# A change to a kernel

A Trainium2 kernel in Tile for eight cores. Each change is traced through the code before it is run; then its result is given, and at the end why.

## The inputs

From the reference program:

~~~python
kernel_name = 'mk_vit_tower_d2_tok_img512_r4_68f498'
~~~

The reference program's inputs, by name, type and shape, before any split over the cores:

~~~text
x: bfloat16 [64, 3, 64, 64]
L0_tok_W: bfloat16 [128, 768]
L0_tok_b: bfloat16 [128]
L0_attn_W_in: bfloat16 [512, 128]
L0_attn_b_in: bfloat16 [512]
L0_attn_W_out: bfloat16 [128, 256]
L0_attn_b_out: bfloat16 [128]
L0_ffn_Wg: bfloat16 [128, 8]
L0_ffn_W1: bfloat16 [8, 128, 128]
L0_ffn_b1: bfloat16 [8, 128]
L0_ffn_W2: bfloat16 [8, 128, 128]
L0_ffn_b2: bfloat16 [8, 128]
L0_ffn_gamma: bfloat16 [8, 128]
L0_ffn_beta: bfloat16 [8, 128]
L1_attn_Wq: bfloat16 [8, 128, 128]
L1_attn_bq: bfloat16 [8, 128]
L1_attn_Wk: bfloat16 [8, 128, 128]
L1_attn_bk: bfloat16 [8, 128]
L1_attn_Wv: bfloat16 [8, 128, 128]
L1_attn_bv: bfloat16 [8, 128]
L1_attn_Wo: bfloat16 [1024, 128]
L1_ffn_gate_w: bfloat16 [8, 128]
L1_ffn_biases: bfloat16 [8]
L1_ffn_w1: bfloat16 [8, 128, 256]
L1_ffn_w3: bfloat16 [8, 128, 256]
L1_ffn_w2: bfloat16 [8, 256, 128]
L1_ffn_sw1: bfloat16 [128, 256]
L1_ffn_sw3: bfloat16 [128, 256]
L1_ffn_sw2: bfloat16 [256, 128]
~~~

## The kernel

This version passes the check below.

~~~python
import math
import concourse.bass as bass
import concourse.tile as tile
from concourse import mybir
BF = mybir.dt.bfloat16
F32 = mybir.dt.float32
ALU = mybir.AluOpType
ACT = mybir.ActivationFunctionType
AX = mybir.AxisListType
PS = bass.MemoryType.PSUM
CORES = ("core_a", "core_b", "hbm")
def input_shard_spec():
    return {
        "x": (CORES, None, None, None),
        "L1_attn_Wq": (CORES, None, None),
        "L1_attn_bq": (CORES, None),
        "L1_attn_Wk": (CORES, None, None),
        "L1_attn_bk": (CORES, None),
        "L1_attn_Wv": (CORES, None, None),
        "L1_attn_bv": (CORES, None),
        "L1_attn_Wo": (CORES, None),
    }
def kernel(tc, ins, outs):
    nc = tc.nc
    ins = {k: v[tuple(slice(None) for _ in v.shape)] for k, v in ins.items()}
    outs = [v[tuple(slice(None) for _ in v.shape)] for v in outs]
    class InOrder:
        def __init__(self, eng):
            self.eng = eng
        def __getattr__(self, name):
            f = getattr(self.eng, name)
            def call(*a, **k):
                r = f(*a, **k)
                return tc.keep_in_program_order(r) if hasattr(r, "ins") else r
            return call
    PE, DVE, SC, GP = InOrder(nc.tensor), InOrder(nc.vector), InOrder(nc.scalar), InOrder(nc.gpsimd)
    from contextlib import ExitStack
    with ExitStack() as es:
        wp = es.enter_context(tc.tile_pool(name="wp", bufs=1))
        sp = es.enter_context(tc.tile_pool(name="sp", bufs=2))
        pres = es.enter_context(tc.tile_pool(name="pres", bufs=1, space=PS))
        ptp = es.enter_context(tc.tile_pool(name="ptp", bufs=2, space=PS))
        pa = es.enter_context(tc.tile_pool(name="pa", bufs=4, space=PS))
        def W(shape, dt, name):
            return wp.tile(shape, dt, name=name)
        MM = lambda out, lhsT, rhs, start=False, stop=False: PE.matmul(
            out, lhsT, rhs, start=start, stop=stop, skip_group_check=True)
        x96 = W([96, 1024], BF, "x96")
        xs = ins["x"].rearrange("b c (i p) w -> (b c i) (p w)", p=16)
        for hh, q in ((0, nc.sync), (1, nc.scalar)):
            q.dma_start(x96[:, hh * 512:(hh + 1) * 512], xs[:, hh * 512:(hh + 1) * 512])
        SC.preload_act_table_set("natural_log_exp_and_others")
        tokW = W([128, 768], BF, "tokW")
        nc.sync.dma_start(tokW[:], ins["L0_tok_W"])
        Win = W([128, 4, 128], BF, "Win")
        nc.sync.dma_start(Win[:], ins["L0_attn_W_in"].rearrange("(c p) d -> p c d", p=128))
        tokb = W([1, 128], BF, "tokb")
        nc.sync.dma_start(tokb[:], ins["L0_tok_b"].unsqueeze(0))
        bin_ = W([1, 512], BF, "bin_")
        nc.sync.dma_start(bin_[:], ins["L0_attn_b_in"].unsqueeze(0))
        Wout = W([128, 256], BF, "Wout")
        nc.sync.dma_start(Wout[:], ins["L0_attn_W_out"])
        bout = W([1, 128], BF, "bout")
        nc.sync.dma_start(bout[:], ins["L0_attn_b_out"].unsqueeze(0))
        qkv = {}
        for n in ("Wq", "Wk", "Wv"):
            t = W([128, 128], BF, n)
            nc.sync.dma_start(t[:], ins["L1_attn_" + n][0])
            qkv[n] = t
        Wo = W([128, 128], BF, "Wo")
        nc.sync.dma_start(Wo[:], ins["L1_attn_Wo"])
        Wg = W([128, 8], BF, "Wg")
        nc.sync.dma_start(Wg[:], ins["L0_ffn_Wg"])
        W1 = W([128, 8, 128], BF, "W1")
        nc.sync.dma_start(W1[:], ins["L0_ffn_W1"].rearrange("e d h -> d e h"))
        W2 = W([128, 8, 128], BF, "W2")
        nc.sync.dma_start(W2[:], ins["L0_ffn_W2"].rearrange("e h d -> h e d"))
        w1 = W([128, 9, 256], BF, "w1")
        nc.sync.dma_start(w1[:, 8, :], ins["L1_ffn_sw1"])
        nc.sync.dma_start(w1[:, 0:8, :], ins["L1_ffn_w1"].rearrange("e d h -> d e h"))
        w3 = W([128, 9, 256], BF, "w3")
        nc.sync.dma_start(w3[:, 8, :], ins["L1_ffn_sw3"])
        nc.sync.dma_start(w3[:, 0:8, :], ins["L1_ffn_w3"].rearrange("e d h -> d e h"))
        w2 = W([128, 9, 2, 128], BF, "w2")
        nc.sync.dma_start(w2[:, 8], ins["L1_ffn_sw2"].rearrange("(h c) d -> h c d", c=2))
        nc.sync.dma_start(w2[:, 0:8], ins["L1_ffn_w2"].rearrange("e (h c) d -> h e c d", c=2))
        def ident(t):
            GP.memset(t[:], 0.0)
            GP.affine_select(out=t[:], in_=t[:], compare_op=ALU.not_equal, fill=1.0, base=0,
                             pattern=[[-1, 128]], channel_multiplier=1)
        idb = W([128, 128], BF, "idb")
        ident(idb)
        idf = W([128, 128], F32, "idf")
        ident(idf)
        zt = W([128, 512], BF, "zt")
        DVE.memset(zt[:], 0.0)
        junk = pres.tile([128, 512], F32, name="junk")
        def warm(n, w=512):
            for _ in range(n):
                MM(junk[:, 0:w], zt[:, 0:128], zt[:, 0:w], start=True, stop=True)
        warm(4)
        warm(1, 320)
        ones = W([1, 256], BF, "ones")
        DVE.memset(ones[:], 1.0)
        nq = W([128, 1], F32, "nq")
        DVE.memset(nq[:], -0.25)
        bqv = W([1, 256], BF, "bqv")
        GP.dma_start(bqv[:, 0:128], ins["L1_attn_bq"])
        GP.dma_start(bqv[:, 128:256], ins["L1_attn_bv"])
        oh = W([8, 8, 128], BF, "oh")
        GP.memset(oh[:], 0.0)
        GP.affine_select(out=oh[:], in_=oh[:], compare_op=ALU.not_equal, fill=1.0, base=0,
                         pattern=[[-1, 8], [0, 128]], channel_multiplier=1)
        b1 = W([8, 128], BF, "b1")
        GP.dma_start(b1[:], ins["L0_ffn_b1"])
        b2 = W([1, 8, 128], BF, "b2")
        GP.dma_start(b2[:], ins["L0_ffn_b2"].unsqueeze(0))
        gam = W([8, 128], BF, "gam")
        GP.dma_start(gam[:], ins["L0_ffn_gamma"])
        bet = W([8, 128], BF, "bet")
        GP.dma_start(bet[:], ins["L0_ffn_beta"])
        gw = W([8, 128], BF, "gw")
        GP.dma_start(gw[:], ins["L1_ffn_gate_w"])
        gbias = W([1, 8], BF, "gbias")
        GP.dma_start(gbias[:], ins["L1_ffn_biases"].unsqueeze(0))
        def transp(srcs, pool=ptp, tag="tp"):
            pt = pool.tile([128, len(srcs), 128], BF, name="pt", tag=tag)
            for i, s in enumerate(srcs):
                PE.transpose(pt[:, i, 0:s.shape[0]], s, idb[0:s.shape[0], 0:s.shape[0]])
            return pt
        xr = W([96, 2, 4, 8, 16], BF, "xr")
        xT = W([128, 2, 3, 128], BF, "xT")
        WT = W([128, 6, 128], BF, "WT")
        xv = x96[:].rearrange("p (h y j z) -> p h j y z", h=2, y=8, j=4)
        res = pres.tile([128, 128], F32, name="res")
        px = []
        for hh in range(2):
            DVE.tensor_copy(xr[:, hh], xv[:, hh])
            px.append(pa.tile([128, 4, 96], BF, name="px", tag="a"))
            for j in range(4):
                PE.transpose(px[hh][:, j, :], xr[:, hh, j].rearrange("p y z -> p (y z)"), idb[0:96, 0:96])
        for hh in range(2):
            d = xT[:, hh].rearrange("p c (b i j) -> p c b i j", b=8, i=4)
            SC.copy(d, px[hh][:].rearrange("p j (b c i) -> p c b i j", b=8, c=3))
        pt = [transp([tokW[:, i * 128:(i + 1) * 128] for i in (3 * h, 3 * h + 1, 3 * h + 2)]) for h in range(2)]
        DVE.tensor_copy(WT[:, 0:3], pt[0][:])
        DVE.tensor_copy(WT[:, 3:6], pt[1][:])
        pwin = transp([Win[:, i, :] for i in range(4)], pa, "a")
        MM(res[:], ones[:, 0:128], tokb[:], start=True)
        for k in range(6):
            MM(res[:], xT[:, k % 2, k // 2, :], WT[:, k, :], stop=(k == 5))
        bin2 = W([1, 512], BF, "bin2")
        DVE.tensor_scalar(bin2[:, 0:256], bin_[:, 0:256], 2.0, None, ALU.mult)
        WinT = W([128, 4, 128], BF, "WinT")
        SC.mul(WinT[:, 0:2], pwin[:, 0:2], 2.0)
        SC.copy(WinT[:, 2:4], pwin[:, 2:4])
        pto = transp([Wout[:, i * 128:(i + 1) * 128] for i in range(2)], pa, "a")
        pqkv = transp([qkv["Wq"][:], qkv["Wk"][:], qkv["Wv"][:]])
        pb = pa.tile([128, 2, 2], BF, name="pb", tag="a")
        PE.transpose(pb[:, 0, 0:1], bqv[:, 0:128], idb[0:1, 0:1])
        PE.transpose(pb[:, 1, 0:1], bqv[:, 128:256], idb[0:1, 0:1])
        RT = 1e5 ** 0.5
        def rsqrt(out, var, bias=0.0):
            l = sp.tile([128, 1], F32, name="lnv")
            SC.activation(l[:], var, ACT.Ln, scale=1e5, bias=1.0)
            SC.activation(out, l[:], ACT.Exp, scale=-0.5, bias=bias)
        def diags(out, col):
            GP.affine_select(out=out[:], in_=col.unsqueeze(2).broadcast_to([128, 8, 128]), compare_op=ALU.is_equal,
                             fill=0.0, base=0, pattern=[[0, 8], [-1, 128]], channel_multiplier=1)
        def layernorm(n, src, want_lo=True):
            st = sp.tile([128, 6], F32, name="st" + n)
            DVE.bn_stats(st[:], src)
            mv = sp.tile([128, 2], F32, name="mv" + n)
            DVE.bn_aggr(mv[:], st[:])
            rs = sp.tile([128, 1], F32, name="rs" + n)
            rsqrt(rs[:], mv[:, 1:2])
            xc = sp.tile([128, 128], F32, name="xc" + n)
            DVE.tensor_scalar(xc[:], src, mv[:, 0:1], RT, ALU.subtract, ALU.mult)
            xh = sp.tile([128, 128], F32, name="xh" + n)
            DVE.tensor_scalar(xh[:], xc[:], rs[:], None, ALU.mult)
            pt = ptp.tile([128, 128], F32, name="ptx", tag="tp")
            PE.transpose(pt[:], xh[:], idf[:])
            hi = sp.tile([128, 128], BF, name="hi" + n)
            DVE.tensor_copy(hi[:], pt[:])
            lo = None
            if want_lo:
                lo = sp.tile([128, 128], BF, name="lo" + n)
                DVE.tensor_sub(lo[:], pt[:], hi[:])
            return hi, lo
        pg = pa.tile([128, 256], F32, name="pg", tag="a")
        ph = pa.tile([128, 256], F32, name="ph", tag="a")
        for c in (2, 3, 0, 1):
            o = (ph if c < 2 else pg)[:, (c % 2) * 128:(c % 2 + 1) * 128]
            MM(o, (bin2 if c < 2 else bin_)[:, c * 128:(c + 1) * 128], ones[:, 0:128], start=(c % 2 == 0))
        MM(ph[:], ones[:, 0:128], ones[:])
        warm(2)
        hi, lo = layernorm("1", res[:])
        SC.preload_act_table_set("exp_and_others")
        WoutT = W([128, 2, 128], F32, "WoutT")
        SC.mul(WoutT[:], pto[:], 0.25)
        for t in (hi, lo):
            for c in range(4):
                o = (ph if c < 2 else pg)[:, (c % 2) * 128:(c % 2 + 1) * 128]
                MM(o, WinT[:, c, :], t[:], stop=(t is lo))
        MM(res[:], ones[:, 0:128], bout[:])
        qkvT = W([128, 3, 128], BF, "qkvT")
        DVE.tensor_copy(qkvT[:], pqkv[:])
        bT = W([128, 2, 1], BF, "bT")
        DVE.tensor_copy(bT[:], pb[:, :, 0:1])
        pAM = pa.tile([128, 258], F32, name="pAM", tag="a")
        MM(pAM[:, 0:128], qkvT[:, 0, :], qkvT[:, 1, :], start=True)
        MM(pAM[:, 128:129], qkvT[:, 1, :], bT[:, 0, :], start=True)
        MM(pAM[:, 129:257], qkvT[:, 2, :], Wo[:], start=True)
        MM(pAM[:, 257:258], Wo[:], bT[:, 1, :], start=True, stop=True)
        th = sp.tile([128, 256], F32, name="th")
        SC.activation(th[:], ph[:], ACT.Tanh, scale=0.25, bias=nq[:])
        tg = sp.tile([128, 256], F32, name="tg")
        SC.activation(tg[:], pg[:], ACT.Tanh, scale=0.5)
        ga = sp.tile([128, 256], F32, name="ga")
        SC.activation(ga[:], tg[:], ACT.Copy, scale=-0.5, bias=0.5)
        GP.memset(ga[:, 0:256:16], 0.0)
        mineA = W([128, 258], BF, "mineA")
        SC.mul(mineA[:, 0:129], pAM[:, 0:129], 128.0 ** -0.5)
        SC.copy(mineA[:, 129:258], pAM[:, 129:258])
        SC.preload_act_table_set("natural_log_exp_and_others")
        pH = [pa.tile([128, 4, 128], F32, name="pH", tag="a") for _ in range(2)]
        u = sp.tile([128, 256], F32, name="u")
        gb = sp.tile([128, 256], F32, name="gb")
        H = [sp.tile([128, 128], F32, name="H%d" % c) for c in range(2)]
        sl = [slice(0, 128), slice(128, 256)]
        for c in range(2):
            DVE.scalar_tensor_tensor(u[:, sl[c]], th[:, sl[c]], 1.0, ph[:, sl[c]], ALU.add, ALU.max)
        for c in range(2):
            DVE.scalar_tensor_tensor(gb[:, sl[c]], tg[:, sl[c]], 1.0, u[:, sl[c]], ALU.add, ALU.mult)
        for i in range(2):
            MM(pH[i][:], b1[:], oh[:, 4 * i:4 * i + 4, :], start=True)
        warm(4)
        for c in range(2):
            DVE.tensor_tensor_scan(H[c][:], ga[:, sl[c]], gb[:, sl[c]], 0.0, ALU.mult, ALU.add)
            MM(res[:], H[c][:], WoutT[:, c, :], stop=(c == 1))
        bmask = W([128, 8, 16], BF, "bmask")
        GP.memset(bmask[:], 1.0)
        GP.affine_select(out=bmask[:], in_=bmask[:], compare_op=ALU.is_ge, fill=0.0, base=0,
                         pattern=[[-16, 8], [0, 16]], channel_multiplier=1)
        GP.affine_select(out=bmask[:], in_=bmask[:], compare_op=ALU.is_ge, fill=0.0, base=15,
                         pattern=[[16, 8], [0, 16]], channel_multiplier=-1)
        allA = W([128, 8, 258], BF, "allA")
        with tc.collective(replica_groups=[list(range(8))], shared_outs=[allA[:]], sems=1) as cc:
            (recv,) = cc.sems
            cc.remote_dma_broadcast_einops(allA[:], mineA[:], remote_sem=recv, repeat="R p f -> S p R f")
            cc.wait_inc(recv, 16, acquire=[allA[:]])
        pY = [pa.tile([128, 4, 128], F32, name="pY", tag="a") for _ in range(2)]
        for i in range(2):
            MM(pY[i][:], ones[:, 0:128], b2[:, 4 * i:4 * i + 4, :], start=True)
        warm(3)
        hi, lo = layernorm("2", res[:])
        pl = ptp.tile([128, 8], F32, name="pl", tag="tp")
        for e in range(8):
            MM(pH[e // 4][:, e % 4, :], W1[:, e, :], hi[:], stop=True)
            if e == 1:
                MM(pl[:], hi[:], Wg[:], start=True)
            if e == 3:
                MM(pl[:], lo[:], Wg[:], stop=True)
        hT = [W([128, 4, 128], BF, "hT%d" % i) for i in range(2)]
        for i in range(2):
            SC.activation(hT[i][:], pH[i][:], ACT.Relu)
        lg = sp.tile([128, 8], F32, name="lg")
        DVE.tensor_copy(lg[:], pl[:])
        mx = sp.tile([128, 8], F32, name="mx")
        DVE.max(mx[:], lg[:])
        o = [sp.tile([128, 8], BF, name="o%d" % k) for k in range(2)]
        for k in range(2):
            DVE.tensor_tensor(o[k][:], lg[:], mx[:, k:k + 1].broadcast_to([128, 8]), ALU.is_equal)
        o1f = sp.tile([128, 8], F32, name="o1f")
        DVE.tensor_tensor(o1f[:], lg[:], mx[:, 1:2].broadcast_to([128, 8]), ALU.is_equal)
        dm = sp.tile([128, 1], F32, name="dm")
        DVE.tensor_sub(dm[:], mx[:, 1:2], mx[:, 0:1])
        od = [W([128, 8, 128], BF, "od%d" % k) for k in range(2)]
        diags(od[0], o[0][:])
        def od1(e):
            DVE.tensor_scalar(od[1][:, e, :], idb[:], o1f[:, e:e + 1], None, ALU.mult)
        for e in range(4):
            od1(e)
        for e in range(8):
            MM(pY[e // 4][:, e % 4], hT[e // 4][:, e % 4], W2[:, e, :], stop=True)
        pn = ptp.tile([8, 2, 128], BF, name="pn", tag="tp")
        for k in range(2):
            PE.transpose(pn[:, k, :], o[k][:], idb[:])
        warm(3)
        ed = sp.tile([128, 1], F32, name="ed")
        SC.activation(ed[:], dm[:], ACT.Exp)
        ls = sp.tile([128, 1], F32, name="ls")
        SC.activation(ls[:], ed[:], ACT.Ln, bias=1.0)
        YE = [W([128, 4, 128], BF, "YE%d" % i) for i in range(2)]
        SC.copy(YE[0][:], pY[0][:])
        lng = sp.tile([128, 2], F32, name="lng")
        LR = 0.5 * math.log(1e5)
        DVE.tensor_scalar(lng[:, 0:1], ls[:], -1.0, LR, ALU.mult, ALU.add)
        DVE.tensor_scalar(lng[:, 1:2], dm[:], ls[:], LR, ALU.subtract, ALU.add)
        for e in range(4, 7):
            od1(e)
        g = sp.tile([128, 2], F32, name="g")
        SC.activation(g[:], lng[:], ACT.Exp)
        SC.copy(YE[1][:], pY[1][:])
        od1(7)
        oT = sp.tile([8, 2, 128], BF, name="oT")
        DVE.tensor_copy(oT[:], pn[:])
        c0 = sp.tile([128, 8], F32, name="c0")
        DVE.tensor_scalar(c0[:], o[0][:], g[:, 0:1], None, ALU.mult)
        oc = sp.tile([128, 8], BF, name="oc")
        DVE.scalar_tensor_tensor(oc[:], o[1][:], g[:, 1:2], c0[:], ALU.mult, ALU.add)
        py = [pa.tile([128, 128], F32, name="py", tag="a") for _ in range(2)]
        for e in range(8):
            MM(py[0][:], od[0][:, e, :], YE[e // 4][:, e % 4], start=(e == 0), stop=(e == 7))
        pGB = ptp.tile([128, 2, 128], F32, name="pGB", tag="tp")
        for k in range(2):
            MM(pGB[:, k, :], oT[:, k, :], gam[:], start=(k == 0), stop=(k == 1))
        GB = sp.tile([128, 2, 128], F32, name="GB")
        SC.copy(GB[:], pGB[:])
        pc = ptp.tile([8, 128], BF, name="pc", tag="tp")
        PE.transpose(pc[:], oc[:], idb[:])
        oTc = sp.tile([8, 128], BF, name="oTc")
        SC.mul(oTc[:], pc[:], 1.0 / RT)
        pgw = ptp.tile([128, 8], BF, name="pgw", tag="tp")
        PE.transpose(pgw[:], gw[:], idb[0:8, 0:8])
        gwT = W([128, 8], BF, "gwT")
        SC.copy(gwT[:], pgw[:])
        for e in range(8):
            MM(py[1][:], od[1][:, e, :], YE[e // 4][:, e % 4], start=(e == 0), stop=(e == 7))
            if e == 5:
                MM(res[:], oTc[:], bet[:])
        w = [sp.tile([128, 128], F32, name="w2k") for _ in range(2)]
        mv = [sp.tile([128, 2], F32, name="mv2k") for _ in range(2)]
        a2 = [sp.tile([128, 1], F32, name="a2k") for _ in range(2)]
        def slot_stats(k):
            st = sp.tile([128, 6], F32, name="st2k")
            DVE.bn_stats(st[:], py[k][:])
            DVE.bn_aggr(mv[k][:], st[:])
            rsqrt(a2[k][:], mv[k][:, 1:2], lng[:, k:k + 1])
        def slot_w(k):
            DVE.scalar_tensor_tensor(w[k][:], py[k][:], mv[k][:, 0:1], GB[:, k, :], ALU.subtract, ALU.mult)
        slot_stats(0)
        kbm = W([128, 8], BF, "kbm")
        DVE.tensor_copy(kbm[:], allA[:, :, 128])
        slot_w(0)
        mbs = sp.tile([128, 1], F32, name="mbs")
        DVE.reduce_sum(mbs[:], allA[:, :, 257], AX.X)
        mbd = sp.tile([128, 128], BF, name="mbd")
        DVE.tensor_copy(mbd[:], mbs[:].broadcast_to([128, 128]))
        slot_stats(1)
        slot_w(1)
        hA = sp.tile([128, 128], F32, name="hA")
        DVE.scalar_tensor_tensor(hA[:], w[0][:], a2[0][:], res[:], ALU.mult, ALU.add)
        h2 = sp.tile([128, 128], F32, name="h2")
        DVE.scalar_tensor_tensor(h2[:], w[1][:], a2[1][:], hA[:], ALU.mult, ALU.add)
        pk = ptp.tile([8, 128], BF, name="pk", tag="tp")
        PE.transpose(pk[:], kbm[:], idb[:])
        kbr = W([8, 128], BF, "kbr")
        SC.copy(kbr[:], pk[:])
        pG = [pa.tile([128, 2, 128], F32, name="pG", tag="a") for _ in range(4)]
        for i in range(4):
            MM(pG[i][:], kbr[:], oh[:, 2 * i:2 * i + 2, :], start=True)
        warm(3)
        MM(res[:], idf[:], h2[:], start=True)
        MM(res[:], mbd[:], idb[:])
        warm(3)
        hi, _ = layernorm("3", h2[:], want_lo=False)
        GT = W([128, 8, 8, 16], BF, "GT")
        for i in range(8):
            MM(pG[i // 2][:, i % 2, :], allA[:, i, 0:128], hi[:], stop=True)
        for i in range(4):
            d = GT[:, :, i * 2:(i + 1) * 2, :].rearrange("p b h q -> p h b q")
            (SC.copy if i % 2 == 0 else DVE.tensor_copy)(d, pG[i][:].rearrange("p h (b q) -> p h b q", b=8))
        Vm = W([128, 8, 128], BF, "Vm")
        pS = ptp.tile([128, 8, 16], F32, name="pS", tag="tp")
        for b in range(8):
            MM(pS[:, b, :], GT[:, b].rearrange("p h q -> p (h q)"), hi[:, b * 16:(b + 1) * 16], start=True, stop=True)
        pV = [pa.tile([128, 4, 128], F32, name="pV", tag="a") for _ in range(2)]
        for hf in range(2):
            MM(pV[hf][:], hi[:], allA[:, hf * 4:(hf + 1) * 4, 129:257], start=True, stop=True)
        warm(4)
        m8 = sp.tile([128, 8], F32, name="m8")
        DVE.reduce_max(m8[:], pS[:], AX.X)
        Sm = sp.tile([128, 8, 16], F32, name="Sm")
        DVE.tensor_sub(Sm[:], pS[:], m8[:].unsqueeze(2).broadcast_to([128, 8, 16]))
        Ex = sp.tile([128, 8, 16], F32, name="Ex")
        SC.activation(Ex[:], Sm[:], ACT.Exp)
        for hf in range(2):
            SC.copy(Vm[:, hf * 4:(hf + 1) * 4, :], pV[hf][:])
        s8 = sp.tile([128, 8], F32, name="s8")
        DVE.reduce_sum(s8[:], Ex[:], AX.X)
        r8 = sp.tile([128, 8], F32, name="r8")
        DVE.reciprocal(r8[:], s8[:])
        P = sp.tile([128, 8, 16], BF, name="P")
        DVE.tensor_mul(P[:], Ex[:], r8[:].unsqueeze(2).broadcast_to([128, 8, 16]))
        pT = ptp.tile([128, 8, 16], BF, name="pT", tag="tp")
        PE.transpose(pT[:].rearrange("p h q -> p (h q)"), P[:].rearrange("p b k -> p (b k)"), idb[:])
        PT = [W([128, 4, 8, 16], BF, "PT%d" % i) for i in range(2)]
        for i in range(2):
            DVE.tensor_mul(PT[i][:], pT[:, 4 * i:4 * i + 4, :].unsqueeze(2).broadcast_to([128, 4, 8, 16]),
                           bmask[:].unsqueeze(1).broadcast_to([128, 4, 8, 16]))
        for h in range(8):
            MM(res[:], PT[h // 4][:, h % 4].rearrange("p b q -> p (b q)"), Vm[:, h, :], stop=(h == 7))
        warm(5)
        hi, lo = layernorm("4", res[:])
        SC.preload_act_table_set("silu_and_others")
        dg = W([128, 8, 128], BF, "dg")
        EX = [[8], [0, 1], [2, 3], [4, 5], [6, 7]]
        U, V, S, HH, PY, Y = {}, {}, {}, {}, {}, {}
        def up(q):
            n = len(EX[q])
            t = pa.tile([128, 2, 2, 128], F32, name="pu", tag="a")
            U[q] = t[:, 0:n]
            if q == 0:
                V[q] = t[:, 1:2]
            else:
                t = pa.tile([128, 2, 2, 128], F32, name="pv", tag="a")
                V[q] = t[:]
            for wt, po in ((w1, U[q]), (w3, V[q])):
                for i, e in enumerate(EX[q]):
                    for c in range(2):
                        MM(po[:, i, c, :], wt[:, e, c:256:2], hi[:], start=True, stop=True)
        def silu(q):
            S[q] = sp.tile([128, 2, 2, 128], BF, name="su")
            SC.activation(S[q][:, 0:len(EX[q])], U[q], ACT.Silu)
        def gate(q):
            n = len(EX[q])
            HH[q] = sp.tile([128, 2, 2, 128], BF, name="hh")
            DVE.tensor_mul(HH[q][:, 0:n], S[q][:, 0:n], V[q])
        def down(q):
            if q:
                PY[q] = ptp.tile([128, 2, 128], F32, name="pyq", tag="tp")
            for i, e in enumerate(EX[q]):
                for c in range(2):
                    if q == 0:
                        MM(res[:], HH[q][:, i, c, :], w2[:, e, c, :], stop=(c == 1))
                    else:
                        MM(PY[q][:, i, :], HH[q][:, i, c, :], w2[:, e, c, :], start=(c == 0), stop=(c == 1))
        def out(q):
            for i, e in enumerate(EX[q]):
                MM(res[:], dg[:, e, :], Y[q][:, i, :])
        def evac(q, f):
            Y[q] = W([128, 2, 128], BF, "Y%d" % q)
            f(Y[q][:], PY[q][:])
        def tiny(n, w=1, dt=F32):
            return sp.tile([128, w], dt, name=n)
        up(1)
        silu(1)
        pl = ptp.tile([128, 16], F32, name="pl4", tag="tp")
        MM(pl[:, 8:16], ones[:, 0:128], gbias[:], start=True)
        for t in (hi, lo):
            MM(pl[:, 8:16], t[:], gwT[:], stop=(t is lo))
        MM(pl[:, 0:8], hi[:], gwT[:], start=True)
        MM(pl[:, 0:8], lo[:], gwT[:], stop=True)
        lg = tiny("lg4", 16)
        up(2)
        silu(2)
        gate(1)
        DVE.tensor_copy(lg[:], pl[:])
        mx = tiny("mx4", 8)
        DVE.max(mx[:], lg[:, 0:8])
        mb = tiny("mb4", 8)
        DVE.max(mb[:], lg[:, 8:16])
        t2 = tiny("t2", 2)
        SC.activation(t2[:], mx[:, 0:2], ACT.Tanh, scale=0.5)
        down(1)
        up(3)
        silu(3)
        o4 = sp.tile([128, 2, 8], F32, name="o4")
        DVE.tensor_tensor(o4[:], lg[:, 8:16].unsqueeze(1).broadcast_to([128, 2, 8]),
                          mb[:, 0:2].unsqueeze(2).broadcast_to([128, 2, 8]), ALU.is_equal)
        gate(2)
        tp = tiny("tp2", 2)
        DVE.tensor_scalar(tp[:], t2[:], 1.0, 1e-20, ALU.add, ALU.max)
        ct = sp.tile([128, 2, 8], F32, name="ct")
        DVE.tensor_mul(ct[:], o4[:], tp[:].unsqueeze(2).broadcast_to([128, 2, 8]))
        sm = tiny("sm")
        DVE.tensor_add(sm[:], tp[:, 0:1], tp[:, 1:2])
        cu = tiny("cu", 8)
        DVE.tensor_add(cu[:], ct[:, 0, :], ct[:, 1, :])
        rc = tiny("rc")
        DVE.reciprocal(rc[:], sm[:])
        evac(1, SC.copy)
        down(2)
        up(4)
        silu(4)
        gate(3)
        cw = tiny("cw", 8, BF)
        DVE.tensor_scalar(cw[:], cu[:], rc[:], None, ALU.mult)
        diags(dg, cw[:])
        evac(2, SC.copy)
        down(3)
        up(0)
        silu(0)
        gate(4)
        evac(3, SC.copy)
        gate(0)
        down(4)
        out(1)
        out(2)
        evac(4, SC.copy)
        out(3)
        out(4)
        down(0)
        fin = W([128, 128], BF, "fin")
        SC.copy(fin[:], res[:])
        every = W([64, 8, 2, 128], BF, "every")
        with tc.collective(replica_groups=[list(range(8))], shared_outs=[every[:]], sems=1) as cc:
            (recv,) = cc.sems
            cc.remote_dma_broadcast_einops(every[:], fin[:], remote_sem=recv, repeat="R (q s) f -> S q R s f", sizes={"s": 2})
            cc.wait_inc(recv, 16, acquire=[every[:]])
        nc.sync.dma_start(outs[0].rearrange("b n d -> (b n) d").rearrange("(r p s) d -> p r s d", p=64, s=2), every[:])
~~~

## The check

Each version is built for the chip and then run in the instruction-level simulator with its race detector on. The run must end, and the outputs must be finite and agree with the reference within bounds. A version can fail by a data race, a semaphore race, a deadlock, NaN or inf, wrong values, a read of memory that it has not written, or a refusal by the build. The simulator fills memory that was never written with NaN and refuses most reads of bytes that still belong to an earlier tile. Tile gives a tile its slot at its first write; tiles of one tag take their slots in the order in which the code first writes them, while other ready work may be reordered; a deadlock over slots is found when the kernel is built. The race detector takes semaphore waits and drains, with what follows from them, as order. Queue order serves between TensorE's matmuls and transposes, except in the row-tile case below; on another engine it does not order a compute instruction's write after an earlier compute instruction's read, whatever the distance. It also counts as data races, when nothing orders them, two engines on one PSUM bank and 32-partition quadrant, reads included; two matmuls from different row tiles of one tiling mode into one bank and quadrant; and two Pool instructions in which different Q7 cores both read or both write the same 16 partitions, the cores being counted from each operand's start partition. A wait on an engine's compute instruction covers its earlier compute instructions. Most reads of SBUF or PSUM bytes last written under another tensor's name are refused, padding included.

## Change 1, to the kernel above

~~~diff
--- before.py
+++ after.py
@@ -47,15 +47,14 @@
             out, lhsT, rhs, start=start, stop=stop, skip_group_check=True)
         x96 = W([96, 1024], BF, "x96")
         xs = ins["x"].rearrange("b c (i p) w -> (b c i) (p w)", p=16)
-        for hh, q in ((0, nc.sync), (1, nc.scalar)):
-            q.dma_start(x96[:, hh * 512:(hh + 1) * 512], xs[:, hh * 512:(hh + 1) * 512])
+        nc.sync.dma_start(x96[:], xs)
+        tokW = W([128, 768], BF, "tokW")
+        nc.scalar.dma_start(tokW[:], ins["L0_tok_W"])
         SC.preload_act_table_set("natural_log_exp_and_others")
-        tokW = W([128, 768], BF, "tokW")
-        nc.sync.dma_start(tokW[:], ins["L0_tok_W"])
+        tokb = W([1, 128], BF, "tokb")
+        nc.sync.dma_start(tokb[:], ins["L0_tok_b"].unsqueeze(0))
         Win = W([128, 4, 128], BF, "Win")
         nc.sync.dma_start(Win[:], ins["L0_attn_W_in"].rearrange("(c p) d -> p c d", p=128))
-        tokb = W([1, 128], BF, "tokb")
-        nc.sync.dma_start(tokb[:], ins["L0_tok_b"].unsqueeze(0))
         bin_ = W([1, 512], BF, "bin_")
         nc.sync.dma_start(bin_[:], ins["L0_attn_b_in"].unsqueeze(0))
         Wout = W([128, 256], BF, "Wout")
@@ -78,12 +77,6 @@
         w1 = W([128, 9, 256], BF, "w1")
         nc.sync.dma_start(w1[:, 8, :], ins["L1_ffn_sw1"])
         nc.sync.dma_start(w1[:, 0:8, :], ins["L1_ffn_w1"].rearrange("e d h -> d e h"))
-        w3 = W([128, 9, 256], BF, "w3")
-        nc.sync.dma_start(w3[:, 8, :], ins["L1_ffn_sw3"])
-        nc.sync.dma_start(w3[:, 0:8, :], ins["L1_ffn_w3"].rearrange("e d h -> d e h"))
-        w2 = W([128, 9, 2, 128], BF, "w2")
-        nc.sync.dma_start(w2[:, 8], ins["L1_ffn_sw2"].rearrange("(h c) d -> h c d", c=2))
-        nc.sync.dma_start(w2[:, 0:8], ins["L1_ffn_w2"].rearrange("e (h c) d -> h e c d", c=2))
         def ident(t):
             GP.memset(t[:], 0.0)
             GP.affine_select(out=t[:], in_=t[:], compare_op=ALU.not_equal, fill=1.0, base=0,
@@ -104,6 +97,8 @@
         DVE.memset(ones[:], 1.0)
         nq = W([128, 1], F32, "nq")
         DVE.memset(nq[:], -0.25)
+        ga = W([128, 256], F32, "ga")
+        DVE.memset(ga[:], 0.0)
         bqv = W([1, 256], BF, "bqv")
         GP.dma_start(bqv[:, 0:128], ins["L1_attn_bq"])
         GP.dma_start(bqv[:, 128:256], ins["L1_attn_bv"])
@@ -145,8 +140,8 @@
         pt = [transp([tokW[:, i * 128:(i + 1) * 128] for i in (3 * h, 3 * h + 1, 3 * h + 2)]) for h in range(2)]
         DVE.tensor_copy(WT[:, 0:3], pt[0][:])
         DVE.tensor_copy(WT[:, 3:6], pt[1][:])
+        MM(res[:], ones[:, 0:128], tokb[:], start=True)
         pwin = transp([Win[:, i, :] for i in range(4)], pa, "a")
-        MM(res[:], ones[:, 0:128], tokb[:], start=True)
         for k in range(6):
             MM(res[:], xT[:, k % 2, k // 2, :], WT[:, k, :], stop=(k == 5))
         bin2 = W([1, 512], BF, "bin2")
@@ -155,10 +150,6 @@
         SC.mul(WinT[:, 0:2], pwin[:, 0:2], 2.0)
         SC.copy(WinT[:, 2:4], pwin[:, 2:4])
         pto = transp([Wout[:, i * 128:(i + 1) * 128] for i in range(2)], pa, "a")
-        pqkv = transp([qkv["Wq"][:], qkv["Wk"][:], qkv["Wv"][:]])
-        pb = pa.tile([128, 2, 2], BF, name="pb", tag="a")
-        PE.transpose(pb[:, 0, 0:1], bqv[:, 0:128], idb[0:1, 0:1])
-        PE.transpose(pb[:, 1, 0:1], bqv[:, 128:256], idb[0:1, 0:1])
         RT = 1e5 ** 0.5
         def rsqrt(out, var, bias=0.0):
             l = sp.tile([128, 1], F32, name="lnv")
@@ -203,6 +194,10 @@
                 o = (ph if c < 2 else pg)[:, (c % 2) * 128:(c % 2 + 1) * 128]
                 MM(o, WinT[:, c, :], t[:], stop=(t is lo))
         MM(res[:], ones[:, 0:128], bout[:])
+        pqkv = transp([qkv["Wq"][:], qkv["Wk"][:], qkv["Wv"][:]])
+        pb = ptp.tile([128, 2, 2], BF, name="pb", tag="tp")
+        PE.transpose(pb[:, 0, 0:1], bqv[:, 0:128], idb[0:1, 0:1])
+        PE.transpose(pb[:, 1, 0:1], bqv[:, 128:256], idb[0:1, 0:1])
         qkvT = W([128, 3, 128], BF, "qkvT")
         DVE.tensor_copy(qkvT[:], pqkv[:])
         bT = W([128, 2, 1], BF, "bT")
@@ -216,12 +211,18 @@
         SC.activation(th[:], ph[:], ACT.Tanh, scale=0.25, bias=nq[:])
         tg = sp.tile([128, 256], F32, name="tg")
         SC.activation(tg[:], pg[:], ACT.Tanh, scale=0.5)
-        ga = sp.tile([128, 256], F32, name="ga")
-        SC.activation(ga[:], tg[:], ACT.Copy, scale=-0.5, bias=0.5)
-        GP.memset(ga[:, 0:256:16], 0.0)
+        SC.activation(ga[:].rearrange("p (s t) -> p s t", t=16)[:, :, 1:], tg[:].rearrange("p (s t) -> p s t", t=16)[:, :, 1:],
+                      ACT.Copy, scale=-0.5, bias=0.5)
         mineA = W([128, 258], BF, "mineA")
         SC.mul(mineA[:, 0:129], pAM[:, 0:129], 128.0 ** -0.5)
         SC.copy(mineA[:, 129:258], pAM[:, 129:258])
+        w3 = W([128, 9, 256], BF, "w3")
+        GP.tensor_copy(w3[:, 8, 0:1], mineA[:, 257:258])
+        nc.sync.dma_start(w3[:, 8, :], ins["L1_ffn_sw3"])
+        nc.sync.dma_start(w3[:, 0:8, :], ins["L1_ffn_w3"].rearrange("e d h -> d e h"))
+        w2 = W([128, 9, 2, 128], BF, "w2")
+        nc.sync.dma_start(w2[:, 8], ins["L1_ffn_sw2"].rearrange("(h c) d -> h c d", c=2))
+        nc.sync.dma_start(w2[:, 0:8], ins["L1_ffn_w2"].rearrange("e (h c) d -> h e c d", c=2))
         SC.preload_act_table_set("natural_log_exp_and_others")
         pH = [pa.tile([128, 4, 128], F32, name="pH", tag="a") for _ in range(2)]
         u = sp.tile([128, 256], F32, name="u")
@@ -289,19 +290,19 @@
         warm(3)
         ed = sp.tile([128, 1], F32, name="ed")
         SC.activation(ed[:], dm[:], ACT.Exp)
+        YE = [W([128, 4, 128], BF, "YE%d" % i) for i in range(2)]
+        SC.copy(YE[0][:], pY[0][:])
         ls = sp.tile([128, 1], F32, name="ls")
         SC.activation(ls[:], ed[:], ACT.Ln, bias=1.0)
-        YE = [W([128, 4, 128], BF, "YE%d" % i) for i in range(2)]
-        SC.copy(YE[0][:], pY[0][:])
         lng = sp.tile([128, 2], F32, name="lng")
         LR = 0.5 * math.log(1e5)
         DVE.tensor_scalar(lng[:, 0:1], ls[:], -1.0, LR, ALU.mult, ALU.add)
         DVE.tensor_scalar(lng[:, 1:2], dm[:], ls[:], LR, ALU.subtract, ALU.add)
         for e in range(4, 7):
             od1(e)
+        SC.copy(YE[1][:], pY[1][:])
         g = sp.tile([128, 2], F32, name="g")
         SC.activation(g[:], lng[:], ACT.Exp)
-        SC.copy(YE[1][:], pY[1][:])
         od1(7)
         oT = sp.tile([8, 2, 128], BF, name="oT")
         DVE.tensor_copy(oT[:], pn[:])
@@ -317,18 +318,12 @@
             MM(pGB[:, k, :], oT[:, k, :], gam[:], start=(k == 0), stop=(k == 1))
         GB = sp.tile([128, 2, 128], F32, name="GB")
         SC.copy(GB[:], pGB[:])
+        for e in range(8):
+            MM(py[1][:], od[1][:, e, :], YE[e // 4][:, e % 4], start=(e == 0), stop=(e == 7))
         pc = ptp.tile([8, 128], BF, name="pc", tag="tp")
         PE.transpose(pc[:], oc[:], idb[:])
         oTc = sp.tile([8, 128], BF, name="oTc")
-        SC.mul(oTc[:], pc[:], 1.0 / RT)
-        pgw = ptp.tile([128, 8], BF, name="pgw", tag="tp")
-        PE.transpose(pgw[:], gw[:], idb[0:8, 0:8])
-        gwT = W([128, 8], BF, "gwT")
-        SC.copy(gwT[:], pgw[:])
-        for e in range(8):
-            MM(py[1][:], od[1][:, e, :], YE[e // 4][:, e % 4], start=(e == 0), stop=(e == 7))
-            if e == 5:
-                MM(res[:], oTc[:], bet[:])
+        warm(2)
         w = [sp.tile([128, 128], F32, name="w2k") for _ in range(2)]
         mv = [sp.tile([128, 2], F32, name="mv2k") for _ in range(2)]
         a2 = [sp.tile([128, 1], F32, name="a2k") for _ in range(2)]
@@ -342,6 +337,12 @@
         slot_stats(0)
         kbm = W([128, 8], BF, "kbm")
         DVE.tensor_copy(kbm[:], allA[:, :, 128])
+        SC.mul(oTc[:], pc[:], 1.0 / RT)
+        pk = ptp.tile([8, 128], BF, name="pk", tag="tp")
+        PE.transpose(pk[:], kbm[:], idb[:])
+        pgw = ptp.tile([128, 8], BF, name="pgw", tag="tp")
+        PE.transpose(pgw[:], gw[:], idb[0:8, 0:8])
+        MM(res[:], oTc[:], bet[:])
         slot_w(0)
         mbs = sp.tile([128, 1], F32, name="mbs")
         DVE.reduce_sum(mbs[:], allA[:, :, 257], AX.X)
@@ -353,17 +354,17 @@
         DVE.scalar_tensor_tensor(hA[:], w[0][:], a2[0][:], res[:], ALU.mult, ALU.add)
         h2 = sp.tile([128, 128], F32, name="h2")
         DVE.scalar_tensor_tensor(h2[:], w[1][:], a2[1][:], hA[:], ALU.mult, ALU.add)
-        pk = ptp.tile([8, 128], BF, name="pk", tag="tp")
-        PE.transpose(pk[:], kbm[:], idb[:])
         kbr = W([8, 128], BF, "kbr")
         SC.copy(kbr[:], pk[:])
+        gwT = W([128, 8], BF, "gwT")
+        SC.copy(gwT[:], pgw[:])
         pG = [pa.tile([128, 2, 128], F32, name="pG", tag="a") for _ in range(4)]
         for i in range(4):
             MM(pG[i][:], kbr[:], oh[:, 2 * i:2 * i + 2, :], start=True)
-        warm(3)
+        warm(2)
         MM(res[:], idf[:], h2[:], start=True)
         MM(res[:], mbd[:], idb[:])
-        warm(3)
+        warm(1)
         hi, _ = layernorm("3", h2[:], want_lo=False)
         GT = W([128, 8, 8, 16], BF, "GT")
         for i in range(8):
@@ -407,19 +408,19 @@
         dg = W([128, 8, 128], BF, "dg")
         EX = [[8], [0, 1], [2, 3], [4, 5], [6, 7]]
         U, V, S, HH, PY, Y = {}, {}, {}, {}, {}, {}
-        def up(q):
-            n = len(EX[q])
+        def up_u(q):
             t = pa.tile([128, 2, 2, 128], F32, name="pu", tag="a")
-            U[q] = t[:, 0:n]
-            if q == 0:
-                V[q] = t[:, 1:2]
-            else:
-                t = pa.tile([128, 2, 2, 128], F32, name="pv", tag="a")
-                V[q] = t[:]
-            for wt, po in ((w1, U[q]), (w3, V[q])):
-                for i, e in enumerate(EX[q]):
-                    for c in range(2):
-                        MM(po[:, i, c, :], wt[:, e, c:256:2], hi[:], start=True, stop=True)
+            U[q] = t[:, 0:len(EX[q])]
+            V[q] = t[:, 1:2]
+            up(w1, U[q], q)
+        def up_v(q):
+            if q:
+                V[q] = pa.tile([128, 2, 2, 128], F32, name="pv", tag="a")[:]
+            up(w3, V[q], q)
+        def up(wt, po, q):
+            for i, e in enumerate(EX[q]):
+                for c in range(2):
+                    MM(po[:, i, c, :], wt[:, e, c:256:2], hi[:], start=True, stop=True)
         def silu(q):
             S[q] = sp.tile([128, 2, 2, 128], BF, name="su")
             SC.activation(S[q][:, 0:len(EX[q])], U[q], ACT.Silu)
@@ -444,64 +445,68 @@
             f(Y[q][:], PY[q][:])
         def tiny(n, w=1, dt=F32):
             return sp.tile([128, w], dt, name=n)
-        up(1)
+        up_u(1)
         silu(1)
+        up_v(1)
+        up_u(2)
+        silu(2)
         pl = ptp.tile([128, 16], F32, name="pl4", tag="tp")
-        MM(pl[:, 8:16], ones[:, 0:128], gbias[:], start=True)
         for t in (hi, lo):
-            MM(pl[:, 8:16], t[:], gwT[:], stop=(t is lo))
-        MM(pl[:, 0:8], hi[:], gwT[:], start=True)
-        MM(pl[:, 0:8], lo[:], gwT[:], stop=True)
+            MM(pl[:, 0:8], t[:], gwT[:], start=(t is hi))
+            MM(pl[:, 8:16], t[:], gwT[:])
+        MM(pl[:, 8:16], ones[:, 0:128], gbias[:], stop=True)
+        up_v(2)
+        gate(1)
         lg = tiny("lg4", 16)
-        up(2)
-        silu(2)
-        gate(1)
         DVE.tensor_copy(lg[:], pl[:])
         mx = tiny("mx4", 8)
         DVE.max(mx[:], lg[:, 0:8])
         mb = tiny("mb4", 8)
         DVE.max(mb[:], lg[:, 8:16])
+        up_u(3)
         t2 = tiny("t2", 2)
         SC.activation(t2[:], mx[:, 0:2], ACT.Tanh, scale=0.5)
-        down(1)
-        up(3)
         silu(3)
         o4 = sp.tile([128, 2, 8], F32, name="o4")
         DVE.tensor_tensor(o4[:], lg[:, 8:16].unsqueeze(1).broadcast_to([128, 2, 8]),
-                          mb[:, 0:2].unsqueeze(2).broadcast_to([128, 2, 8]), ALU.is_equal)
+                         mb[:, 0:2].unsqueeze(2).broadcast_to([128, 2, 8]), ALU.is_equal)
+        up_v(3)
+        down(1)
         gate(2)
         tp = tiny("tp2", 2)
-        DVE.tensor_scalar(tp[:], t2[:], 1.0, 1e-20, ALU.add, ALU.max)
+        GP.tensor_scalar(tp[:], t2[:], 1.0, 1e-20, ALU.add, ALU.max)
         ct = sp.tile([128, 2, 8], F32, name="ct")
-        DVE.tensor_mul(ct[:], o4[:], tp[:].unsqueeze(2).broadcast_to([128, 2, 8]))
+        GP.tensor_tensor(ct[:], o4[:], tp[:].unsqueeze(2).broadcast_to([128, 2, 8]), ALU.mult)
         sm = tiny("sm")
-        DVE.tensor_add(sm[:], tp[:, 0:1], tp[:, 1:2])
+        GP.tensor_tensor(sm[:], tp[:, 0:1], tp[:, 1:2], ALU.add)
         cu = tiny("cu", 8)
-        DVE.tensor_add(cu[:], ct[:, 0, :], ct[:, 1, :])
+        GP.tensor_tensor(cu[:], ct[:, 0, :], ct[:, 1, :], ALU.add)
+        cw = tiny("cw", 8, BF)
         rc = tiny("rc")
         DVE.reciprocal(rc[:], sm[:])
+        GP.tensor_scalar(cw[:], cu[:], rc[:], None, ALU.mult)
+        diags(dg, cw[:])
+        up_u(4)
+        silu(4)
         evac(1, SC.copy)
+        up_v(4)
         down(2)
-        up(4)
-        silu(4)
         gate(3)
-        cw = tiny("cw", 8, BF)
-        DVE.tensor_scalar(cw[:], cu[:], rc[:], None, ALU.mult)
-        diags(dg, cw[:])
+        up_u(0)
+        up_v(0)
+        silu(0)
         evac(2, SC.copy)
+        gate(4)
         down(3)
-        up(0)
-        silu(0)
-        gate(4)
         evac(3, SC.copy)
         gate(0)
-        down(4)
         out(1)
         out(2)
+        down(4)
         evac(4, SC.copy)
         out(3)
+        down(0)
         out(4)
-        down(0)
         fin = W([128, 128], BF, "fin")
         SC.copy(fin[:], res[:])
         every = W([64, 8, 2, 128], BF, "every")
~~~

### Trace

1. The hunks in order.
 - `x96` becomes one sync DMA. `tokW` moves to the scalar queue, and `tokb` goes ahead of `Win`.
 - The `w3`/`w2` loads move below `mineA`, behind a Pool copy into `w3[:, 8, 0:1]`.
 - `ga` becomes a `wp` tile, zeroed by DVE; ScalarE then writes columns 1..15 of each 16.
 - The `tokb` matmul goes before `pwin`.
 - `pqkv` and `pb` move after layernorm 1, and `pb` goes from tag "a" to "tp".
 - The `YE` copies are reordered among `ls` and `g`.
 - The `py[1]` loop goes before `pc`. `oTc`, `pk`, `pgw` and the `bet` matmul move into the slot-statistics stretch, and `gwT` follows `kbr`.
 - `up` is split into `up_u`/`up_v`, and `pl4` is grouped differently.
 - The gate arithmetic goes to Pool.
 - The tail order of `down`, `out`, `evac` and `silu` changes, with `out(4)` after `down(0)`.

2. Loads. `nc.sync.dma_start(x96[:], xs)` moves [96, 1024], the union of the two old halves, so every byte read by `xr` is written. `ones` is memset before the moved `tokb` matmul. Closed.

3. `w3`. `GP.tensor_copy(w3[:, 8, 0:1], mineA[:, 257:258])` has bf16 SBUF on both sides, legal for Pool. Column 257 is written by `SC.copy(mineA[:, 129:258], ...)` just above. Could the DMA into `w3[:, 8, :]` land before the Pool write and leave the wrong element? Both write the same tile, so Tile tracks the write-after-write and makes the DMA wait. The expert DMA names `0:8`, disjoint bytes. The broadcast of `mineA` later only reads it. `up_v` reads `w3` long afterwards under the same name. Closed.

4. `ga`. The view `(s t)` with t=16 and `[:, :, 1:]` gives [128, 16, 15] for both output and input. The columns 0, 16, ..., 240 stay 0.0 from `DVE.memset(ga[:], 0.0)`, the same set that `GP.memset(ga[:, 0:256:16], 0.0)` zeroed. The scan therefore reads no unwritten byte, and the values are the same.

5. Tag "a", four slots. First writes: px0→0, px1→1, pwin→2, pto→3, pg→0, ph→1, pAM→2, pH0→3, pH1→0, pY0→1, pY1→2, py0→3, py1→0, pG0..3→1,2,3,0, pV0→1, pV1→2.
 - pg precedes ph because the loop starts with c=2.
 - pAM needs pwin read: the two `WinT` writes are earlier on ScalarE.
 - pH0 needs pto read: `SC.mul(WoutT...)` is earlier.
 - pH1 needs pg read by `tg`; pY0 needs ph read by `th` and `u`; pY1 needs pAM read by `mineA`.
 - pG3 needs py1 read by `slot_w(1)`.
 All these readers come earlier in the code.

6. Tag "tp", two slots: pt0→0, pt1→1, ptx1→0, pqkv→1, pb→0, ptx2→1, pl→0, pn→1, pGB→0, pc→1, pk→0, pgw→1, ptx3→0, pS→1, pT→0, ptx4→1, pl4→0, PY1→1, PY2→0, PY3→1, PY4→0. `pb` waits for the `hi`/`lo` reads of ptx1, both before it. Its transposes write one element of each padded pair, and only `pb[:, :, 0:1]` is read.

7. Does the new middle deadlock? TensorE runs py0, pGB, py1, pc, warm, pk, pgw, `bet`.
 - pk waits for `GB` (earlier on ScalarE) and `kbm`, which follows only `slot_stats(0)`'s DVE work and the collective. The collective needs `mineA`, not later TensorE work.
 - pgw waits for `SC.mul(oTc[:], pc[:], ...)`, which sits on ScalarE after slot 0's Ln and Exp. Those need only py0 and `lng`.
 - `bet` needs `oTc`, and `hA` reads `res` after it in code order.
 - `kbr` follows slot 1's rsqrt; the pG matmuls follow. ptx3 waits for `kbr` and pS waits for `gwT`, both earlier. No cycle.

8. `YE`. ScalarE order is `ed`, YE0, `ls`, YE1, `g`. YE1 needs only pY1, whose matmuls are already issued, and `g` needs `lng` from DVE, which needs only `ls` and `dm`. Closed.

9. Does `pl4` lose data? The first matmul has `start=(t is hi)` on columns 0:8. The Trainium skill's PSUM page says a `first_mm` matmul clears the bits of its whole 2 KiB bank over the quadrants written. Columns 8:16 then have clear bits, so the hi matmul there overwrites. The lo matmuls and the bias accumulate, and no second start occurs. The result equals the old sum up to fp32 rounding, and `o4` compares against a maximum from the same `lg`.

10. Tail, tag "a": pu1→3, pv1→0, pu2→1, pv2→2, pu3→3, pv3→0, pu4→1, pv4→2, pu0→3. pu3 waits for `silu(1)`, pv3 for `gate(1)`, pu4 for `silu(2)`, pv4 for `gate(2)`, pu0 for `silu(3)`; each is earlier in code. For q=0, `V[q] = t[:, 1:2]` survives because `up_v` replaces it only under `if q:`.

11. Tail, tags "su" and "hh", two slots each. su3 waits for `gate(1)`, su4 for `gate(2)`, su0 for `gate(3)`. hh3 waits for `down(1)`, hh4 for `down(2)`, hh0 for `down(3)`.
 - TensorE: u1 v1 u2 pl4 v2 u3 v3 d1 u4 v4 d2 u0 v0 d3 out1 out2 d4 out3 d0 out4.
 - ScalarE: s1 s2 t2 s3 s4 evac1 s0 evac2 evac3 evac4 fin.
 - DVE: gate1 lg mx mb o4 gate2 rc gate3 gate4 gate0.
 d2 needs pl4 read by `lg`; d3 needs evac1; d4 needs evac2. s0 needs v0 and gate3. gate3 needs `rc`, hence Pool's `sm`, hence `t2`, earlier on ScalarE. gate0 needs d3, which needs gate3 and evac1 only. Every wait points backwards.

12. Pool arithmetic. `t2`, `tp`, `o4`, `ct`, `cu`, `rc` and `cw` are all SBUF, so the no-PSUM rule holds. `cw` waits for `rc` on DVE, and `rc` waits for `sm`, issued earlier on Pool. All operands start at partition 0, so each Q7 core keeps its own 16 partitions. Dependences between neighbours get Tile's semaphores. `diags(dg, ...)` follows `cw`.

13. `out(4)` after `down(0)`'s stop: does the stop drop later adds? The Trainium skill's PSUM page says the last-matmul flag has no effect on hardware, and the bits of `res` remain set. `bout` and `bet` already accumulate into `res` after a stop. `fin` reads after `out(4)`. In up_u(0)/up_v(0), starts clear bits but each region is a complete single matmul, and `silu(0)` comes after both.

14. Space: `ga` drops from two rotating buffers to one, and nothing else grows. Build refusal has no visible ground.

15. Weighing: no fault was met. The riskiest new access is pgw taking pc's bank in the middle of the statistics, closed by `SC.mul(oTc[:], pc[:], 1.0 / RT)` standing before it with no dependence on later TensorE work. The next is the Pool write under the `w3` DMA, which Tile orders. The forecast is a pass, with some residue for builder rules on Pool operands.

Verdict before the run: it passes the check (chance of passing: 88 in 100).

### Result

The version passed the check.

## Why change 1 passed

A near version read memory that it had not written, or went out of bounds:

~~~text
concourse.bass_interp.WorkerFailure: Worker process crashed during simulation: 1 (exit code 1), 2 (exit code 1), 3 (exit code 1), 4 (exit code 1), 5 (exit code 1), 6 (exit code 1), 7 (exit code 1), 8 (exit code 1)
Worker 1 raised RuntimeError: Attempt to read data for sbuf tensor oTc_455 (id: 90) accessed memory that's uninitialized
(The other workers' errors are in this exception's `raised`, and on stderr.)
~~~

From that version to this one:

~~~diff
--- before.py
+++ after.py
@@ -325,5 +325,4 @@
         oTc = sp.tile([8, 128], BF, name="oTc")
         warm(2)
-        MM(res[:], oTc[:], bet[:])
         w = [sp.tile([128, 128], F32, name="w2k") for _ in range(2)]
         mv = [sp.tile([128, 2], F32, name="mv2k") for _ in range(2)]
@@ -344,4 +343,5 @@
         pgw = ptp.tile([128, 8], BF, name="pgw", tag="tp")
         PE.transpose(pgw[:], gw[:], idb[0:8, 0:8])
+        MM(res[:], oTc[:], bet[:])
         slot_w(0)
         mbs = sp.tile([128, 1], F32, name="mbs")
~~~

The place most easily broken is `MM(res[:], oTc[:], bet[:])`. Change 1 moves the write of `oTc` from straight after the `pc` transpose to `SC.mul(oTc[:], pc[:], 1.0 / RT)`, after `kbm`. A reader of `oTc` therefore has to move below it as well. Here it does: the order is `SC.mul`, the `pk` and `pgw` transposes, then the matmul. Tile takes a read-after-write dependency from the order in which the code traces accesses, so TensorE waits for ScalarE.

In the near version the matmul stood after `warm(2)`, above `SC.mul`. No write of `oTc` had been traced there, so the matmul had nothing to wait for, and the later `SC.mul` could only become a write after that read. The message says exactly this: a read of `oTc_455` "accessed memory that's uninitialized". The two hunks only move that one line. In the kernel before the change, `SC.mul` stood above the loop with `if e == 5`, which protected the same matmul.

The rule comes from the check and the message: most reads of unwritten bytes are refused, this matmul's read of `oTc` among them. `res` is safe in the new order too, since `hA` reads it further down and the matmul adds without `start`.

On a chip. No chip run of this version is shown, and a pass in the simulator leaves that open.

The trace in hindsight. The forecast was right. Step 7 decided it, placing `bet` after `SC.mul(oTc[:], pc[:], ...)`. It used that line chiefly to free pc's slot for pgw and said only that "`bet` needs `oTc`"; it did not test that the write precedes the read in code, the point on which the near version failed.

One false step: step 6, "Its transposes write one element of each padded pair". The Trainium skill's PSUM page has a last 2-byte slot without a partner paired with zero, so each transpose fills both halves of its 4-byte word; only `[:, :, 0:1]` is read, so nothing follows.

The slot sequences in steps 5, 6, 10 and 11 recount correctly. The pass settles step 15's doubt about builder rules on Pool operands.

To carry over. When a change moves the write of a small operand later in the code, check that every read of that tile moves below the write too, because Tile makes a reader wait only for writes traced before it.
